# A change to a kernel

A Trainium2 kernel in raw Bass. Each change is traced through the code before it is run; then its result is given, and at the end why.

## The inputs

From the reference program:

~~~python
kernel_name = 'mk_gps_d2_gnn_r32_e562d3'
~~~

The reference program's inputs, by name, type and shape:

~~~text
x: float32 [625, 256]
src: int32 [20000]
dst: int32 [20000]
L0_gnn_W_l: float32 [256, 256]
L0_gnn_W_r: float32 [256, 256]
L0_gnn_att: float32 [4, 64]
L0_gnn_bias: float32 [256]
L0_gnn_gamma: float32 [256]
L0_gnn_beta: float32 [256]
L0_mix_ln1_g: float32 [256]
L0_mix_ln1_b: float32 [256]
L0_mix_Wx: float32 [256, 256]
L0_mix_bx: float32 [256]
L0_mix_Wq: float32 [32, 4]
L0_mix_Wk: float32 [32, 4]
L0_mix_Wv: float32 [32, 32]
L0_mix_Wo: float32 [256, 256]
L0_mix_bo: float32 [256]
L0_mix_ln2_g: float32 [256]
L0_mix_ln2_b: float32 [256]
L0_mix_W1: float32 [256, 1024]
L0_mix_b1: float32 [1024]
L0_mix_W2: float32 [1024, 256]
L0_mix_b2: float32 [256]
L0_ffn_gate_w: float32 [256, 16]
L0_ffn_gate_b: float32 [16]
L0_ffn_w1: float32 [16, 256, 512]
L0_ffn_w2: float32 [16, 256, 512]
L0_ffn_w3: float32 [16, 512, 256]
L1_gnn_Wq: float32 [256, 256]
L1_gnn_bq: float32 [256]
L1_gnn_Wk: float32 [256, 256]
L1_gnn_bk: float32 [256]
L1_gnn_Wv: float32 [256, 256]
L1_gnn_bv: float32 [256]
L1_gnn_Wskip: float32 [256, 256]
L1_gnn_bskip: float32 [256]
L1_gnn_Wgate: float32 [1, 768]
L1_gnn_bgate: float32 [1]
L1_gnn_ln_w: float32 [256]
L1_gnn_ln_b: float32 [256]
L1_gnn_prelu_a: float32 []
L1_mix_kln_weight: float32 [8, 1, 32]
L1_mix_kln_bias: float32 [8, 1, 32]
L1_mix_vln_weight: float32 [8, 1, 32]
L1_mix_vln_bias: float32 [8, 1, 32]
L1_ffn_ln1_w: float32 [256]
L1_ffn_ln2_w: float32 [256]
L1_ffn_wq: float32 [256, 256]
L1_ffn_wk: float32 [128, 256]
L1_ffn_wv: float32 [128, 256]
L1_ffn_wo: float32 [256, 256]
L1_ffn_router_w: float32 [8, 256]
L1_ffn_w1: float32 [8, 682, 256]
L1_ffn_w2: float32 [8, 256, 682]
L1_ffn_w3: float32 [8, 682, 256]
~~~

## The kernel

This version passes the check below. Parts that the changes do not touch are left out, as marked.

~~~python
from contextlib import ExitStack
import numpy as np
import concourse.bass as bass
from concourse import mybir
ALU = mybir.AluOpType
ACT = mybir.ActivationFunctionType
AX = mybir.AxisListType
F32 = mybir.dt.float32
BF16 = mybir.dt.bfloat16
F32R = mybir.dt.float32r
FP16 = mybir.dt.float16
I32 = mybir.dt.int32
U32 = mybir.dt.uint32
N, D, E = 625, 256, 20000
P, T = 125, 5
K2 = D // 128
CHUNKS = [(0, 375, (0, 1, 2)), (375, 250, (3, 4))]
H = 4
# ... lines 19 to 46 left out
CW = HALF + 1
# ... lines 48 to 52 left out
VECS = [["att", "ln1_g", "ln1_b", "bo", "ln2_g", "ln2_b", "b2", "g_bias", "g_gamma", "g_beta"],
# ... lines 54 to 56 left out
V_GATEB = len(VECS[0]) * D
V_SIZE0 = V_GATEB + NE0
V_BGATE = len(VECS[1]) * D
V_PRELU = V_BGATE + 1
V_SIZE = V_PRELU + 1
# ... lines 62 to 73 left out
SLOTS = 128
# ... lines 75 to 82 left out
UNITS1 = [TILES1[:4], TILES1[4:]]
NBLK1 = (2 * N - NE1) // SLOTS + NE1
# ... lines 85 to 102 left out
    before = 16 * SINGLE * G * (1 - which) + 8 * (j - SINGLE * G + odd * (1 - 2 * which))
    return g * (8 * G) + before
class Chain:
    def __init__(self, eng, sem, base=0):
        self.eng, self.sem, self.base, self.n = eng, sem, base, 0
    def note(self, ins):
        self.n += 1
        return ins.then_inc(self.sem, 1)
    def fence(self):
        self.eng.wait_ge(self.sem, self.base + self.n)
    def link(self, ins):
        self.note(ins)
        self.fence()
ARENA = 18436
def build(nc, x_in, src_in, dst_in, rows_in, vec0_in, vec1_in, fb_in, w0_in, w1_in, w2_in, mixw_in, exp0_in,
          exp0o_in, exp1_in, exp1o_in, exp1r_in, rope_in, out):
    ctx = ExitStack()
    with ctx:
        sems = {}
        def sem(name):
            if name not in sems:
                sems[name] = ctx.enter_context(nc.semaphore(name))
            return sems[name]
        def sb(name, shape, dt=F32):
            return ctx.enter_context(nc.sbuf_tensor(name, shape, dt))
        xl_tab = nc.dram_tensor("xl_tab", [N, D], F32).ap()
        row_tab = [nc.dram_tensor(f"row_tab{i}", [N, D], F32).ap() for i in range(2)]
# ... lines 130 to 132 left out
        vec = sb("vec", [128, V_SIZE])
# ... lines 134 to 137 left out
        ident = sb("ident", [128, 128])
# ... lines 139 to 143 left out
        x, xn, tc = (sb(n, [P, T, D]) for n in ("x", "xn", "tc"))
        tab, tde = sb("tab", [P, 2, T, D]), sb("tde", [P, 2, T, D])
        ta, tb, td, te = tab[:, 0, :, :], tab[:, 1, :, :], tde[:, 0, :, :], tde[:, 1, :, :]
        xlr = sb("xlr", [P, T, 2 * D])
        fmaps = sb("fmaps", [128, 4, K2, N])
        fa, fb_, fc, fd = (fmaps[:, i, :, :] for i in range(4))
        kvbd = sb("kvbd", [NBLK * KR, D])
        ckv = sb("ckv", [128, K2, 128])
        stats, mv, rstd = sb("stats", [P, T, 6]), sb("mv", [P, T, 2]), sb("rstd", [P, T])
# ... lines 153 to 155 left out
        lg, pr = sb("lg", [P, T, NE0]), sb("pr", [P, T, NE0])
        rsum, rinv = sb("rsum", [P, T]), sb("rinv", [P, T])
# ... lines 158 to 162 left out
        nblocks, first, upto = sb("nblocks", [P, NE0]), sb("first", [P, NE0]), sb("upto", [P, NE0])
# ... lines 164 to 168 left out
        before = sb("before", [P, P], BF16)
# ... lines 170 to 175 left out
        node_id = sb("node_id", [P, T, 2], FP16)
        topw = sb("topw", [P, T, 2])
        wstored = sb("wstored", [P, T, 2])
# ... lines 179 to 184 stand in the diff
        tiny = sb("tiny", [P, 1])
        edge_ids = sb("edge_ids", [P, 3, EC], I32)
        srci, dsti, celli = (edge_ids[:, w, :] for w in range(3))
# ... lines 188 to 236 left out
        SDENSE = [(0, 1), (5, 6), (2, 3), (4, 1), (0, 6)]
# ... lines 238 to 279 left out
        banks = [ctx.enter_context(nc.psum_tensor(f"bank{b}", [128, 512], F32)) for b in range(BANKS)]
# ... lines 281 to 289 left out
        def Vt(layer, name, width=D):
            i = VECS[layer].index(name) * D
            return vec[0:P, i:i + width]
        def W(name, k):
            o, c = WOFF[name]
            return wres[:, k, o:o + c]
# ... lines 296 to 298 left out
        def got(eng, name):
            b, n, _ = ticket[name if isinstance(name, tuple) else (name,)]
            eng.wait_ge(full[b], n)
            return banks[b], free[b]
# ... lines 303 to 306 left out
        def read_out(eng, *key):
            last = {}
            for name, (b, _, n) in ticket.items():
                if name[:len(key)] == key:
                    last[b] = max(last.get(b, 0), n)
            assert last, key
            for b, n in last.items():
                eng.wait_ge(free[b], n)
# ... lines 315 to 317 left out
        steps = [(m, h) for m in range(T) for h in range(H)]
# ... lines 319 to 337 left out
        def _(pe):
            def group(name):
                b = ring["at"] % ring["n"]
                ring["at"] += 1
                return bank_for(name, b)
# ... lines 343 to 352 left out
            def to_fm(name, src):
                for k in range(K2):
                    for c, (off, w, tiles) in enumerate(CHUNKS):
                        bank, done = group((name, k, c))
                        for t in tiles:
# ... lines 358 to 363 stand in the diff
                    for k in range(ks):
                        mm = pe.matmul(bank[0:P, 0:width], f[:, k, t * P:(t + 1) * P], rhs(k),
                                       start=(k == 0), stop=(k == ks - 1))
                    mm.then_inc(done, 1)
            def linear_fm(name, f, weights, m_tiles, ks=K2):
                for m in range(m_tiles):
                    for c, (off, w, _) in enumerate(CHUNKS):
                        bank, done = group((name, m, c))
                        for k in range(ks):
                            mm = pe.matmul(bank[:, 0:w], W(weights, k)[:, m * 128:(m + 1) * 128],
                                           f[:, k, off:off + w], start=(k == 0), stop=(k == ks - 1))
                        mm.then_inc(done, 1)
            pe.wait_ge(sem("ident"), 2)
            pe.wait_ge(sem("xn"), T)
# ... lines 378 to 570 left out
            def experts(name, nblk, units, w_in, w_out, n_out):
# ... lines 572 to 602 left out
                def output(b, s):
# ... lines 604 to 606 left out
                    flat = [x for tiles in units for x in tiles]
# ... lines 608 to 620 left out
                def combine(b, s):
                    k = b - (nblk - KEPT[name])
                    pe.wait_ge(sem(name + "_ids"), nblk)
                    pe.wait_ge(sem(name + "_xsT"), nblk)
                    pe.wait_ge(sem(name + "_ycopied"), b + 1)
                    pe.wait_ge(sem("spread"), kept_before(name) + k + 1)
                    for t in range(T):
                        pe.matmul(kept_sum(t), row_hots[:, k, t * P:(t + 1) * P], y_of(k, s), start=(k == 0),
                                  stop=True, skip_group_check=True).then_inc(sem("combined"), 1)
# ... lines 630 to 650 left out
            for c, (off, w, tiles) in enumerate(CHUNKS):
                pe.wait_ge(sem("xn"), T + tiles[-1] + 1)
# ... lines 653 to 671 left out
            pe.wait_ge(sem("xn"), 3 * T)
# ... lines 673 to 688 left out
            attend("l1", l1_scores, lambda t, h: xlr[:, t, h * HD:h * HD + VW], all_tiles)
            pe.wait_ge(sem("cmix"), 1)
            for k in range(K2):
                bank, done = group(("ckv", k))
                for t in range(T):
# ... lines 694 to 711 stand in the diff
            def l2_scores(i, m, h):
                for c, off, w, _ in chunks_upto(m + 1):
                    bank, done = group(("l2", "s", i, c))
                    pe.matmul(bank[0:P, 0:w], fq[:, h % 2, h // 2, m * P:(m + 1) * P], fc[:, 0, off:off + w],
                              start=True, stop=True).then_inc(done, 1)
            attend("l2", l2_scores, lambda t, h: td[:, t, (h // 2) * HD:(h // 2) * HD + VW], causal_tiles)
            read_out(pe, "l2", "agg")
# ... lines 719 to 726 stand in the diff
            experts("e1", NBLK1, UNITS1,
                    lambda s, q, k, m, rows: exw[:, s, (q * 2 + k) * HID1 + m * HT1:(q * 2 + k) * HID1 + m * HT1 + rows],
                    lambda s, m: exo_r[:, s, :] if m == 5 else exo[0:HT1, s, m * D:(m + 1) * D], 2)
        @block.vector
# ... lines 731 to 740 stand in the diff
                for _ in range(3):
                    own.link(v.tensor_tensor(sq, dst, dst, ALU.mult))
                    own.link(v.scalar_tensor_tensor(sq, sq, -0.5, val, ALU.mult, ALU.mult))
                    own.link(v.scalar_tensor_tensor(dst, sq, 1.5, dst, ALU.add, ALU.mult))
            def layernorm(src, dst, eps, done, stats_of=range(T)):
                for t in stats_of:
                    own.note(v.bn_stats(stats[:, t, :], src[:, t, :]))
                own.fence()
                for t in range(T):
                    own.note(v.bn_aggr(mv[:, t, :], stats[:, t, :]))
                own.fence()
                inverse_root(rstd[:, :], mv[:, :, 1], 1.0, eps)
                for t in range(T):
                    v.tensor_scalar(dst[:, t, :], src[:, t, :], mv[:, t, 0:1], rstd[:, t:t + 1], ALU.subtract,
                                    ALU.mult).then_inc(done[0], 1)
                dve.wait_ge(done[0], done[1])
            def affine(dst, layer, g, b, done):
                own.link(v.tensor_tensor(dst[:, :, :], dst[:, :, :], V(layer, g), ALU.mult))
                v.tensor_tensor(dst[:, :, :], dst[:, :, :], V(layer, b), ALU.add).then_inc(done, 1)
# ... lines 760 to 778 stand in the diff
            def row_sums(r):
                return banks[T + r][0:P, 0:len(PIECES[r]) * D]
# ... lines 781 to 793 left out
            def add_rows(g, *pieces):
                s = g % 2
                dve.wait_ge(sem(f"gathered{s}"), (g // 2 + 1) * (G * 16))
                for r in pieces:
# ... lines 798 to 801 left out
                    ins = v.tensor_tensor(piece, piece, row_sums(r), ALU.add)
                    if r < NP - 1:
                        ins.then_inc(sem("z_read"), 1)
# ... lines 805 to 826 left out
            def onehot_columns(g, s, columns):
                for j in columns:
                    at = bass.ds(g * G + j, 1)
                    v.tensor_scalar(oh_dst[s][:, j, :], iota_n[:, :], dstf[:, at], None, ALU.is_equal)
                    ins = v.tensor_scalar(oh_src[s][:, j, :], iota_n[:, 0:CW], srcf[:, at], src_step[:, at],
# ... lines 832 to 909 left out
            layernorm(x, xn, 1e-5, (sem("xn"), T))
# ... lines 911 to 922 left out
            for t in range(T):
                bank, freed = got(dve, ("lr", t))
                v.tensor_copy(xlr[:, t, :], bank[0:P, :]).then_inc(freed, 1)
# ... lines 926 to 930 left out
            v.tensor_tensor(xr_lo, xr, xr_hi.bitcast(F32), ALU.subtract).then_inc(sem("xr_parts"), 1)
            layernorm(xn, ta, 1e-5, (sem("ln"), T))
            dve.wait_ge(sem("vec0_in"), 16)
            affine(ta, 0, "ln1_g", "ln1_b", sem("mixh"))
# ... lines 935 to 961 left out
            v.tensor_tensor(q4, q4, spread(qst), ALU.subtract).then_inc(sem("qshift"), 1)
# ... lines 963 to 983 left out
            for c, (off, w, _) in enumerate(CHUNKS):
                bank, freed = got(dve, ("qkv", 1, c))
                v.tensor_copy(fb_[:, 1, off:off + w], bank[:, 0:w]).then_inc(freed, 1)
            add_rows(2, 1, 2)
            score_rows(2)
            for t in range(T):
                bank, freed = got(dve, ("attn", t))
                v.tensor_tensor(tb[:, t, :], bank[0:P, 0:D], tb[:, t, :], ALU.add).then_inc(freed, 1)
            read_out(dve, "attn")
            layernorm(tb, ta, 1e-5, (sem("ln"), 2 * T))
            dve.wait_ge(sem("vec0b_in"), 16)
            affine(ta, 0, "ln2_g", "ln2_b", sem("h2"))
# ... lines 996 to 1001 left out
            def add_mix(*tiles):
                for t in tiles:
                    bank, freed = got(dve, ("m2", t))
                    v.tensor_tensor(tb[:, t, :], bank[0:P, 0:D], tb[:, t, :], ALU.add).then_inc(freed, 1)
# ... lines 1006 to 1021 left out
            v.tensor_tensor(xl_lo, xl, xl_hi.bitcast(F32), ALU.subtract).then_inc(sem("xl_parts"), 1)
# ... lines 1023 to 1046 left out
            def normalize(name, m, guard, dst):
                cols = slice(m * H, (m + 1) * H)
                dve.wait_ge(sem(name + "_prob"), (m + 1) * H)
# ... lines 1050 to 1053 left out
                dve.wait_ge(sem(name + "_sum"), (m + 1) * H)
# ... lines 1055 to 1078 left out
            def from_banks(name, mask, scale, tiles_of):
                def take(i, m, h):
# ... lines 1081 to 1090 left out
                    else:
                        dve.sem_inc(sem(name + "_max"), 1)
                return take
            def table_maxima(m):
                dve.wait_ge(sem(f"sdense{m}"), 32 * len(PARTS))
                first, second = (sdense[q] for q in SDENSE[m])
                v.tensor_tensor(first, first, second, ALU.max).then_inc(sem("merged"), 1)
# ... lines 1098 to 1104 left out
            def average(m):
# ... lines 1106 to 1108 left out
                v.tensor_scalar(tc[:, m, :], te[:, m, :], 0.0, None, ALU.min).then_inc(sem("elu_min"), 1)
# ... lines 1110 to 1130 left out
            def norm_again(*tiles):
# ... lines 1132 to 1137 left out
                for t in tiles:
                    v.tensor_scalar(xn[:, t, :], x[:, t, :], mv[:, t, 0:1], rstd[:, t:t + 1], ALU.subtract, ALU.mult)\
                        .then_inc(sem("xn"), 1)
# ... lines 1141 to 1158 left out
            read_out(dve, "l0", "agg")
            dve.wait_ge(sem("xn"), 2 * T)
            def route(name, gate_name, ne, nblk, bias, eps):
# ... lines 1162 to 1168 stand in the diff
                    read_out(dve, gate_name, t)
                    own.link(v.max(top8[:, t, :], lg[:, t, 0:ne]))
                    own.note(v.max_index(topi[:, t, :], top8[:, t, :], lg[:, t, 0:ne]))
                own.fence()
# ... lines 1173 to 1194 left out
                v.tensor_tensor(rank[:, :, 0:ne], bank[0:P, 0:T * NE0].rearrange("p (t e) -> p t e", t=T)[:, :, 0:ne],
                                first[:, 0:ne].unsqueeze(1).to_broadcast([P, T, ne]), ALU.add).then_inc(freed, 1)
# ... lines 1197 to 1209 left out
                def shift_logits():
# ... lines 1211 to 1215 left out
                def shares():
# ... lines 1217 to 1222 left out
                    own.link(v.tensor_scalar(rsum[:, :], rsum[:, :], eps, None, ALU.add))
                    own.link(v.reciprocal(rinv[:, :], rsum[:, :]))
                    own.note(v.tensor_scalar(slot_cols[:, :], slot_at[:, :], stored_slots, None, ALU.add))
                    v.tensor_tensor(wtop[:, :, :], wtop[:, :, :], rinv[:, :].unsqueeze(2).to_broadcast([P, T, 2]),
                                    ALU.mult).then_inc(sem(name + "_routed"), 1)
                    dve.wait_ge(sem(name + "_routed"), 4)
# ... lines 1229 to 1235 stand in the diff
                    after(dve, sem(name + "_shift"), b)
                    base = FOLDS * b + (FOLDS * (NBLK0 - PLAIN) if name == "e1" else 0) - FOLDS * PLAIN
                    here = sel[:, s, :, :]
# ... lines 1239 to 1246 left out
                    def fold(k, ins):
                        ins.then_inc(sem("folds"), 1)
# ... lines 1249 to 1266 left out
                def step(b, q):
# ... lines 1268 to 1273 left out
                    for j, tiles in enumerate(units):
                        buf = j if nu == 2 else s
                        dve.wait_ge(sem(name + "_silu"), b * nu + (j + 1))
                        for i0, m0, n, rows in runs(tiles):
                            ins = v.tensor_tensor(hid[0:rows, s, m0:m0 + n, :],
# ... lines 1279 to 1281 left out
                        ins.then_inc(sem(name + "_mul"), 1)
# ... lines 1283 to 1287 left out
                def spread_rows(b):
# ... lines 1289 to 1292 left out
                    first, second = (f.rearrange("p (t n) -> p n t", t=T) for f in (row_hots[:, k, :], other_hots))
# ... lines 1294 to 1297 left out
                    first = row_hots[:, k, :]
                    v.tensor_tensor(first, first, other_hots, ALU.add).then_inc(sem("spread"), 1)
# ... lines 1300 to 1306 left out
                shift_logits()
                node_ids(0, 0)
                select(1, 1)
                node_ids(1, 1)
                select(2, 0)
# ... lines 1312 to 1317 stand in the diff
                        own.note(v.tensor_scalar(nmask[:, m, :], cnt[:, m, :], -1.0, -BIG, ALU.is_lt, ALU.mult))
                    own.fence()
# ... lines 1320 to 1322 left out
                copy_y(nblk - 1, (nblk - 1) % 2)
# ... lines 1324 to 1335 left out
            shift_logits, shares = route("e0", "gate0", NE0, NBLK0, vec[0:P, V_GATEB:V_GATEB + NE0], 0.0)
            experts("e0", NBLK0, UNITS0, shift_logits, shares, lambda t: own.note(v.bn_stats(stats[:, t, :], x[:, t, :])))
            layernorm(x, xn, 1e-5, (sem("xn"), 3 * T), stats_of=())
            from_fm("xnT2", fa)
            for c, (off, w, _) in enumerate(CHUNKS):
                bank, freed = got(dve, ("gq", 1, c))
                for rows, to in halves(1, off, w):
                    ins = v.tensor_scalar(to, bank[rows, 0:w], fbias[rows, FB_BQ + 1:FB_BQ + 2], None, ALU.add)
                ins.then_inc(freed, 1)
# ... lines 1345 to 1349 left out
            for t in range(T):
                bank, freed = got(dve, ("gvs", t))
                v.tensor_tensor(xlr[:, t, :], bank[0:P, :], Vt(1, "bv", 2 * D), ALU.add)\
# ... lines 1353 to 1365 stand in the diff
                elif i == 1:
                    own.link(v.tensor_scalar(hstat[:, 0, :], hstat[:, 0, :], 1.0 / DH, None, ALU.mult))
                    own.link(v.tensor_tensor(heads(td), heads(xn), hb(0), ALU.subtract))
                elif i == 2:
                    own.link(v.tensor_tensor(tc[:, :, :], td[:, :, :], td[:, :, :], ALU.mult))
                elif i == 3:
                    own.link(v.tensor_reduce(hstat[:, 1, :], heads(tc), AX.X, ALU.add))
                elif i == 4:
                    inverse_root(hstat[:, 2, :], hstat[:, 1, :], 1.0 / (DH - 1), 0.0)
                elif i == 5:
                    own.link(v.scalar_tensor_tensor(hstat[:, 1, :], hstat[:, 1, :], 1.0 / (DH - 1), hstat[:, 2, :],
# ... lines 1377 to 1382 stand in the diff
                    own.link(v.tensor_tensor(tc[:, :, :], td[:, :, :], V(1, "vln_w"), ALU.mult))
                elif i == 10:
                    own.link(v.tensor_tensor(tc[:, :, :], tc[:, :, :], V(1, "vln_b"), ALU.add))
                elif i == 12:
                    own.link(v.tensor_tensor(td[:, :, :], td[:, :, :], V(1, "kln_w"), ALU.mult))
# ... lines 1388 to 1442 stand in the diff
            attend("l2", from_banks("l2", lambda m, off, w: lower[:, (T - 1 - m) * P + off:(T - 1 - m) * P + off + w],
                                    HD ** -0.5, causal_tiles),
                   causal_tiles, lambda o, a: v.tensor_copy(o, a), te)
            from_fm("yT", fa)
            for t in range(T):
# ... lines 1448 to 1466 stand in the diff
                    for c, (off, w, _) in enumerate(CHUNKS):
                        bank, freed = got(act, (name, m, c))
                        a.activation(f[:, m, off:off + w], bank[:, 0:w], func, bias=fbias[:, bias + m:bias + m + 1])\
                            .then_inc(freed, 1)
            def hot_rows(g, s, late):
                act.wait_ge(sem(f"rows{s}"), g * 8 + (16 - 8 * s))
                after(act, sem("z_made"), g * NP - NP)
                for t in range(T + 1):
                    if t < T:
                        a.activation(apart[late, s][:, t, :], edge_row[late, s][0:P, :], ACT.Abs,
                                     bias=node_neg[:, t:t + 1]).then_inc(sem("apart"), 1)
                    if t > 0:
                        act.wait_ge(sem("apart"), g * T + t)
                        ins = a.activation(hot[late, s][:, t - 1, :], apart[late, s][:, t - 1, :], ACT.Relu,
                                           scale=-1.0, bias=1.0)
                ins.then_inc(sem("rows_hot"), 1)
            def read_counts(segment):
# ... lines 1484 to 1487 left out
                for m in range(T):
                    ins = a.activation(to[:, m, :], banks[m][0:P, 0:CW], ACT.Copy)
                ins.then_inc(sem("counts_read"), 1)
            def split_counts(segment):
                counts, steps = split_buffers(segment)
# ... lines 1493 to 1519 left out
            a.activation(te[:, :, 0:32], te[:, :, 0:32], ACT.Exp).then_inc(sem("qexp"), 1)
            hot_rows(2, 0, 0)
            for c, (off, w, _) in enumerate(CHUNKS):
                bank, freed = got(act, ("qkv", 0, c))
                a.activation(fb_[:, 0, off:off + w], bank[:, 0:w], ACT.Copy).then_inc(freed, 1)
# ... lines 1525 to 1536 left out
            def attend(name, tiles_of):
                def exponentials(i):
# ... lines 1539 to 1542 left out
                    a.activation(prob[:, i % 3, 0:w], masked[:, i % 3, 0:w], ACT.Exp, bias=rneg[:, i:i + 1],
                                 scale=-1.0, accum_out=rden[:, i:i + 1]).then_inc(sem(name + "_prob"), 1)
                def turned_out(i):
                    if i >= 3:
                        act.wait_ge(sem(name + "_sum"), i - 2)
                    for c, off, w, _ in chunks_upto(tiles_of(steps[i][0])):
                        bank, freed = got(act, (name, "pT", i, c))
                        a.activation(probT[:, i % 3, off:off + w], bank[0:P, 0:w], ACT.Copy).then_inc(freed, 1)
# ... lines 1551 to 1560 left out
                    return
                for i in range(len(steps) + 2):
                    if i < len(steps):
# ... lines 1564 to 1569 stand in the diff
            def shares(name, ne):
                act.wait_ge(sem(name + "_sh"), 1)
                a.activation(pr[:, :, 0:ne], lg[:, :, 0:ne], ACT.Exp).then_inc(sem(name + "_exp"), 1)
                a.activation(topw[:, :, :], topw[:, :, :], ACT.Exp).then_inc(sem(name + "_exp"), 1)
            def experts(name, nblk, units):
                nu = len(units)
                def copy_turned(b, s):
                    act.wait_ge(sem(name + "_turned"), b + 1)
                    after(act, sem(name + "_hid"), (b - 1) * nu)
                    a.activation(xsT[:, s, :, :], banks[0][:, 0:2 * SLOTS].rearrange("p (k n) -> p k n", k=K2),
                                 ACT.Copy).then_inc(sem(name + "_xsT"), 1)
                def store(b, s):
                    act.wait_ge(sem(name + "_ycopied"), b + 1)
                    act.dma_start(slot_y[bass.ds(b * SLOTS, SLOTS), :], ys[:, s, :])\
                        .then_inc(sem(f"{name}_stored{s}"), 16)
                def step(b, q):
                    s = q % 2
                    static = isinstance(b, int)
                    if static and b == 4 + (nblk - 8) // 4 * 4:
                        fetch_info()
                    if not (static and b + 1 >= nblk):
                        copy_turned(b + 1, 1 - s)
                    for j, tiles in enumerate(units):
                        buf = j if nu == 2 else s
                        act.wait_ge(sem(name + "_hid"), b * nu + (j + 1))
                        after(act, sem(name + "_mul"), b * nu + (j - 1))
                        for i0, m0, n, rows in runs(tiles):
                            ins = a.activation(silu[0:rows, buf, i0:i0 + n, :],
                                               banks[1 + buf][0:rows, i0 * SLOTS:(i0 + n) * SLOTS]
                                               .rearrange("p (m n) -> p m n", n=SLOTS), ACT.Silu)
                        ins.then_inc(sem(name + "_silu"), 1)
                    if not (static and (b == 0 or b - 1 >= nblk - KEPT[name])):
                        store(b - 1, 1 - s)
                    if static and b == 3:
                        act.wait_ge(sem(name + "_routed"), 4)
                        act.dma_start(slot_rows[0].rearrange("(p c) -> p c", p=P),
                                      slotf[:, :, :].rearrange("p j t -> p (j t)"))\
                            .then_inc(sem("x_in"), 16)
                        act.dma_start(slot_rows[1].rearrange("(p c) -> p c", p=P),
                                      wtop[:, :, :].rearrange("p t j -> p (t j)"))\
                            .then_inc(sem("x_in"), 16)
                def fetch_info():
                    act.wait_ge(sem("x_in"), 16 * len(PARTS) + 32 * (1 + int(name[1])))
                    for w in range(2):
                        act.dma_start(row_info[:, w, :], slot_rows[w].partition_broadcast(128))\
                            .then_inc(sem("wlr_in"), 16)
                copy_turned(0, 0)
                block_steps(act, nblk, step)
# ... lines 1618 to 1633 left out
            for m in range(T):
                a.activation(cnt[:, m, :], cnt[:, m, :], ACT.Ln, bias=tiny[:, :]).then_inc(sem("log_met"), 1)
# ... lines 1636 to 1641 left out
            for c, (off, w, _) in enumerate(CHUNKS):
                bank, freed = got(act, ("gq", 0, c))
                for rows, to in halves(0, off, w):
                    ins = a.activation(to, bank[rows, 0:w], ACT.Identity, bias=fbias[rows, FB_BQ:FB_BQ + 1])
# ... lines 1646 to 1658 stand in the diff
        def _(pool):
            p = nc.gpsimd
            own = Chain(pool, sem("pool_own"))
            own.note(p.memset(ident[:, :], 0.0))
# ... lines 1663 to 1666 left out
            p.affine_select(out=ident[:, :], in_=ident[:, :], compare_op=ALU.not_equal, fill=1.0, base=0,
                            pattern=[[-1, 128]], channel_multiplier=1).then_inc(sem("ident"), 2)
# ... lines 1669 to 1700 left out
            for q in range(4):
                ins = p.memset(block32[32 * q:32 * q + 32, 32 * q:32 * q + 32], 1.0)
            ins.then_inc(sem("blocks"), 1)
# ... lines 1704 to 1709 left out
            def scatter(g, b, j):
# ... lines 1711 to 1713 left out
                pool.sem_inc(sem("pool_turn"), 1)
# ... lines 1715 to 1718 left out
            def turn(g, b):
                pool.wait_ge(sem("indices"), g + 1)
                pool.wait_ge(sem("scored"), g - 1)
                pool.sem_inc(sem("pool_turn"), 1)
# ... lines 1723 to 1750 left out
            def choices(name, tab, nblk):
                def gather_rows(b, q):
                    pool.wait_ge(sem(name + "_ids"), b + 1)
                    after(pool, sem(name + "_turned"), b - 3)
                    pool.sem_inc(sem("pool_turn"), 1)
# ... lines 1756 to 1760 left out
                for s in range(2):
                    pool.wait_ge(sem(f"{name}_stored{s}"), 16 * ((nblk - KEPT[name] + 1 - s) // 2))
# ... lines 1763 to 1773 left out
        def _(sp):
# ... lines 1775 to 1800 left out
            sp.dma_start(vec[:, 0:V_FIRST], vec0_in[0:V_FIRST].partition_broadcast(128)).then_inc(sem("vec0_in"), 16)
# ... lines 1802 to 1835 left out
            sp.wait_ge(sem("l0_max"), H)
# ... lines 1837 to 1859 left out
            def store_rows(name, tab, src):
                for rows in PARTS:
                    sp.dma_start(tab.rearrange("(t p) d -> p t d", p=P)[rows], src[rows, :, :])\
                        .then_inc(sem(name + "_tab"), 16)
            sp.wait_ge(sem("xn"), 2 * T)
            store_rows("e0", row_tab[0], xn)
            expert_weights("e0", NBLK0, 1, exp0_in, [exp0o_in])
            sp.wait_ge(sem("e0_routed"), 3)
            sp.dma_start(wres[:, :, 0:W_SIZES[1]], w1_in).then_inc(sem("w1_in"), 16)
            sp.dma_start(vec[:, 0:V_SIZE], vec1_in.partition_broadcast(128)).then_inc(sem("vec1_in"), 16)
# ... lines 1870 to 1877 stand in the diff
                for rows in PARTS:
                    sp.dma_start(out[t * P:(t + 1) * P, :][rows], x[rows, t, :]).then_inc(sem("out"), 16)
            sp.wait_ge(sem("out"), T * 16 * len(PARTS))
def kernel(**inputs):
# ... lines 1882 to 1892 left out
    l1 = [a["L1_gnn_bv"], a["L1_gnn_bskip"], a["L1_gnn_Wgate"], a["L1_gnn_ln_w"], a["L1_gnn_ln_b"],
# ... lines 1894 to 1904 left out
    def expert(win, wgate, wout, rows):
        n_exp, _, hidden = win.shape
# ... lines 1907 to 1911 left out
    exp0, exp0o, _ = expert(a["L0_ffn_w1"], a["L0_ffn_w2"], a["L0_ffn_w3"], HT0)
# ... lines 1913 to 1938 left out
    for name, v in arrays.items():
        v = np.ascontiguousarray(v)
        in_map[f"in_{name}"] = v
        args.append(nc.dram_tensor(f"in_{name}", v.shape, mybir.dt.from_np(v.dtype), kind="ExternalInput").ap())
    args.append(nc.dram_tensor("out_x", (N, D), F32, kind="ExternalOutput").ap())
    build(nc, *args)
    return run_bass_kernel_spmd(nc, [in_map], core_ids=[0]).results[0]["out_x"]
~~~

## The check

Each version is built for the chip and then run in the instruction-level simulator with its race detector on. The run must end, and the outputs must be finite and agree with the reference within bounds. A version can fail by a data race, a semaphore race, a deadlock, NaN or inf, wrong values, a read of memory that it has not written, or a refusal by the build. The simulator fills memory that was never written with NaN and refuses most reads of bytes that still belong to an earlier tile. The race detector takes semaphore waits and drains, with what follows from them, as order. Queue order serves between TensorE's matmuls and transposes, except in the row-tile case below; on another engine it does not order a compute instruction's write after an earlier compute instruction's read, whatever the distance. It also counts as data races, when nothing orders them, two engines on one PSUM bank and 32-partition quadrant, reads included; two matmuls from different row tiles of one tiling mode into one bank and quadrant; and two Pool instructions in which different Q7 cores both read or both write the same 16 partitions, the cores being counted from each operand's start partition. A wait on an engine's compute instruction covers its earlier compute instructions. Most reads of SBUF or PSUM bytes last written under another tensor's name are refused, padding included.

## Change 1, to the kernel above

~~~diff
--- before.py
+++ after.py
@@ -179,6 +179,7 @@
         slot_at, slot_cols = sb("slot_at", [128, 8]), sb("slot_cols", [128, 8])
         slot_rel = sb("slot_rel", [P, 2 * T])
         ids = sb("ids", [SLOTS, 4, 1], I32)
+        twice = sb("twice", [P, 2 * T])
         gpart, gate = sb("gpart", [P, 3, T]), sb("gate", [P, T])
         rneg, rden, rrec = (sb(n, [P, T * H]) for n in ("rneg", "rden", "rrec"))
         rneg_a = sb("rneg_a", [P, T * H])
@@ -358,6 +359,14 @@
                             mm = pe.transpose(bank[:, t * P - off:t * P - off + P],
                                               src[:, t, k * 128:(k + 1) * 128], ident[0:P, 0:P])
                         mm.then_inc(done, 1)
+            def turned(name, src, c):
+                off, w, tiles = CHUNKS[c]
+                for k in range(K2):
+                    bank, done = group(name + (k,))
+                    for t in tiles:
+                        mm = pe.transpose(bank[:, t * P - off:t * P - off + P], src[:, t, k * 128:(k + 1) * 128],
+                                          ident[0:P, 0:P])
+                    mm.then_inc(done, 1)
             def linear_tm(name, f, rhs, width, ks=K2):
                 for t in range(T):
                     bank, done = group((name, t))
@@ -694,18 +703,30 @@
                     mm = pe.matmul(bank[:, 0:128], td[:, t, k * 128:(k + 1) * 128], tc[:, t, k * 128:(k + 1) * 128],
                                    start=(t == 0), stop=(t == T - 1))
                 mm.then_inc(done, 1)
-            read_out(pe, "ckv")
+            pe.wait_ge(sem("x_mixed"), 1)
+            outs = []
             for t in range(T):
                 bank, done = group(("cout", t))
+                outs.append((bank, done))
+                pe.matmul(bank[0:P, 0:D], ident[0:P, 0:P], x[:, t, :], start=True, stop=True, skip_group_check=True)
+            read_out(pe, "ckv")
+            for t, (bank, done) in enumerate(outs):
                 for k in range(K2):
                     mm = pe.matmul(bank[0:P, k * 128:(k + 1) * 128], fa[:, k, t * P:(t + 1) * P], ckv[:, k, :],
-                                   start=True, stop=True)
+                                   start=False, stop=True, skip_group_check=True)
                 mm.then_inc(done, 1)
-            pe.wait_ge(sem("ah"), 1)
-            to_fm("ahT", ta)
-            read_out(pe, "ahT")
-            for name, tiles in (("aq", K2), ("aqr", K2), ("ak", 1), ("akr", 1)):
-                linear_fm(name, fa, name, tiles)
+            for c, (off, w, tiles) in enumerate(CHUNKS):
+                pe.wait_ge(sem("ah"), tiles[-1] + 1)
+                turned(("ahT", c), ta, c)
+                for k in range(K2):
+                    read_out(pe, "ahT", c, k)
+                for name, m_tiles in (("aq", K2), ("aqr", K2), ("ak", 1), ("akr", 1)):
+                    for m in range(m_tiles):
+                        bank, done = group((name, c, m))
+                        for k in range(K2):
+                            mm = pe.matmul(bank[:, 0:w], W(name, k)[:, m * 128:(m + 1) * 128], fa[:, k, off:off + w],
+                                           start=(k == 0), stop=(k == K2 - 1))
+                        mm.then_inc(done, 1)
             linear_tm("av", fa, lambda k: W("av", k), 128)
             pe.wait_ge(sem("roped"), 10)
             read_out(pe, "av")
@@ -719,8 +740,9 @@
             to_fm("yT", te)
             read_out(pe, "yT")
             linear_tm("ao", fa, lambda k: W("ao", k), D)
-            pe.wait_ge(sem("flat"), 1)
-            to_fm("flatT", ta)
+            for c, (off, w, tiles) in enumerate(CHUNKS):
+                pe.wait_ge(sem("weighed"), tiles[-1] + 1)
+                turned(("flatT", c), ta, c)
             read_out(pe, "flatT")
             linear_tm("gate1", fa, lambda k: W("gate1", k), NE1)
             ranks("e1", NE1)
@@ -731,10 +753,14 @@
         def _(dve):
             own = Chain(dve, sem("dve_own"))
             v = nc.vector
-            def inverse_root(dst, src, times, plus):
+            def inverse_root(dst, src, times, plus, second=None):
                 n = dst.shape[1]
                 val, bits, sq = root[:, 0, 0:n], root[:, 1, 0:n], root[:, 2, 0:n]
-                own.link(v.tensor_scalar(val, src, times, plus, ALU.mult, ALU.add))
+                if second is None:
+                    own.link(v.tensor_scalar(val, src, times, plus, ALU.mult, ALU.add))
+                else:
+                    own.note(v.tensor_scalar(val[:, 0:n // 2], src, times, plus, ALU.mult, ALU.add))
+                    own.link(v.tensor_scalar(val[:, n // 2:n], src, second[0], second[1], ALU.mult, ALU.add))
                 own.link(v.tensor_scalar(bits.bitcast(I32), val.bitcast(I32), 1, None, ALU.logical_shift_right))
                 own.link(v.tensor_scalar(dst.bitcast(I32), bits.bitcast(I32), -1.0, float(0x5F3759DF), ALU.mult,
                                          ALU.add))
@@ -760,19 +786,14 @@
             def mean_square(src, junk, t):
                 own.note(v.tensor_tensor_reduce(junk[:, t, :], src[:, t, :], src[:, t, :], 1.0 / D, 0.0, ALU.mult,
                                                 ALU.add, rsum[:, t:t + 1]))
-            def mean_square_of_normed():
-                own.link(v.tensor_tensor(rsum[:, :], rstd[:, :], rstd[:, :], ALU.mult))
-                own.link(v.tensor_tensor(rsum[:, :], rsum[:, :], mv[:, :, 1], ALU.mult))
-            def rmsnorm(src, dst, weight, done):
-                inverse_root(rstd[:, :], rsum[:, :], 1.0, 1e-6)
-                for t in range(T):
-                    ins = v.scalar_tensor_tensor(dst[:, t, :], src[:, t, :], rstd[:, t:t + 1], Vt(1, weight), ALU.mult,
-                                                 ALU.mult)
-                ins.then_inc(done, 1)
             def from_fm(name, dst):
                 for c, (off, w, _) in enumerate(CHUNKS):
                     bank, freed = got(dve, (name, 1, c))
                     v.tensor_copy(dst[:, 1, off:off + w], bank[:, 0:w]).then_inc(freed, 1)
+            def chunk_from_fm(name, dst, c):
+                off, w, _ = CHUNKS[c]
+                bank, freed = got(dve, (name, c, 1))
+                v.tensor_copy(dst[:, 1, off:off + w], bank[:, 0:w]).then_inc(freed, 1)
             def copy_indices(g, b):
                 v.tensor_copy(idx_ring[:, b % 4, :, :], edge_ids[:, :, bass.ds(g * G, G)]).then_inc(sem("indices"), 1)
             att_rows = banks[T + NP - 1][0:P, D:2 * D]
@@ -1162,7 +1183,7 @@
                 for t in range(T):
                     bank, freed = got(dve, (gate_name, t))
                     if bias is None:
-                        ins = v.tensor_copy(lg[:, t, 0:ne], bank[0:P, 0:ne])
+                        ins = v.tensor_scalar(lg[:, t, 0:ne], bank[0:P, 0:ne], rstd[:, t:t + 1], None, ALU.mult)
                     else:
                         ins = v.tensor_tensor(lg[:, t, 0:ne], bank[0:P, 0:ne], bias, ALU.add)
                     ins.then_inc(freed, 1)
@@ -1229,7 +1250,7 @@
                     own.link(v.scalar_tensor_tensor(wstored[:, :, :], slotf[:, :, :].rearrange("p j t -> p t j"),
                                                     stored_slots, wtop[:, :, :], ALU.is_lt, ALU.mult))
                 return shift_logits, shares
-            def experts(name, nblk, units, shift_logits, shares, then):
+            def experts(name, nblk, units, shift_logits, shares, then, beside=None):
                 nu = len(units)
                 def select(b, s):
                     after(dve, sem(name + "_nodes"), b - 1)
@@ -1312,6 +1333,8 @@
                 shares()
                 node_ids(2, 2)
                 select(3, 1)
+                if beside is not None:
+                    beside()
                 block_steps(dve, nblk, step)
                 if name == "e0":
                     for m in range(T):
@@ -1353,13 +1376,41 @@
                     .then_inc(freed, 1)
             heads = lambda a: a[:, :, :].rearrange("p t (h c) -> p (t h) c", h=NBLK)
             hb = lambda r: hstat[:, r, :].unsqueeze(2).to_broadcast([P, T * NBLK, DH])
-            def gate_parts(t):
-                skip = xlr[:, t, D:2 * D]
-                own.link(v.tensor_tensor(ta[:, t, :], skip, te[:, t, :], ALU.subtract))
-                for j, (a, w) in enumerate(((skip, "wg_skip"), (te[:, t, :], "wg_rst"), (ta[:, t, :], "wg_diff"))):
-                    own.note(v.tensor_tensor_reduce(tb[:, t, :], a, Vt(1, w), 1.0, 0.0, ALU.mult, ALU.add,
-                                                    gpart[:, j, t:t + 1]))
-                    own.fence()
+            skip_weight, rst_weight, junk = tb[:, 0, :], tb[:, 1, :], tb[:, 2, :]
+            skip = lambda t: xlr[:, t, D:2 * D]
+            def gate_weights():
+                own.note(v.tensor_tensor(skip_weight, Vt(1, "wg_skip"), Vt(1, "wg_diff"), ALU.add))
+                own.link(v.tensor_tensor(rst_weight, Vt(1, "wg_rst"), Vt(1, "wg_diff"), ALU.subtract))
+            def gate_skip(t):
+                own.link(v.tensor_tensor_reduce(junk, skip(t), skip_weight, 1.0, 0.0, ALU.mult, ALU.add,
+                                                gpart[:, 0, t:t + 1]))
+            def gate_rest(t):
+                own.note(v.tensor_tensor(ta[:, t, :], skip(t), te[:, t, :], ALU.subtract))
+                own.link(v.tensor_tensor_reduce(junk, te[:, t, :], rst_weight, 1.0, 0.0, ALU.mult, ALU.add,
+                                                gpart[:, 1, t:t + 1]))
+            def gate_logits(a, b):
+                own.link(v.tensor_tensor(gate[:, a:b], gpart[:, 0, a:b], gpart[:, 1, a:b], ALU.add))
+                v.tensor_scalar(gate[:, a:b], gate[:, a:b], vec[0:P, V_BGATE:V_BGATE + 1], -80.0, ALU.add, ALU.max)\
+                    .then_inc(sem("glogit"), 1)
+            def gated(n, *tiles):
+                a, b = tiles[0], tiles[-1] + 1
+                dve.wait_ge(sem("gated"), n)
+                own.link(v.tensor_scalar(gate[:, a:b], gate[:, a:b], 1.0, None, ALU.add))
+                own.link(v.reciprocal(gate[:, a:b], gate[:, a:b]))
+                for t in tiles:
+                    own.note(v.scalar_tensor_tensor(te[:, t, :], ta[:, t, :], gate[:, t:t + 1], te[:, t, :], ALU.mult,
+                                                    ALU.add))
+                own.fence()
+                for t in tiles:
+                    own.note(v.bn_stats(stats[:, t, :], te[:, t, :]))
+            def centred(*tiles):
+                own.fence()
+                for t in tiles:
+                    own.note(v.bn_aggr(mv[:, t, :], stats[:, t, :]))
+                own.fence()
+                for t in tiles:
+                    own.note(v.scalar_tensor_tensor(ta[:, t, :], te[:, t, :], mv[:, t, 0:1], Vt(1, "ln_w"),
+                                                    ALU.subtract, ALU.mult))
             def beside_l1(i):
                 if i == 0:
                     own.link(v.tensor_reduce(hstat[:, 0, :], heads(xn), AX.X, ALU.add))
@@ -1377,6 +1428,8 @@
                                                     ALU.mult, ALU.mult))
                     own.link(v.tensor_scalar(hstat[:, 1, :], hstat[:, 1, :], 1e-5, None, ALU.add))
                     own.link(v.reciprocal(hstat[:, 2, :], hstat[:, 1, :]))
+                    gate_weights()
+                    gate_skip(0)
                 elif i == 6:
                     own.link(v.tensor_tensor(heads(td), heads(td), hb(2), ALU.mult))
                 elif i == 8:
@@ -1388,55 +1441,96 @@
                 elif i == 14:
                     v.tensor_tensor(td[:, :, :], td[:, :, :], V(1, "kln_b"), ALU.add).then_inc(sem("cmix"), 1)
                 elif i == 16:
-                    own.link(v.tensor_tensor(x[:, :, :], x[:, :, :], xn[:, :, :], ALU.add))
+                    v.tensor_tensor(x[:, :, :], x[:, :, :], xn[:, :, :], ALU.add).then_inc(sem("x_mixed"), 1)
+                    dve.wait_ge(sem("x_mixed"), 1)
+                elif i in (7, 15):
+                    gate_skip(1 + (i - 7) // 8)
+                elif i == 18:
+                    gate_skip(3)
+                    gate_skip(4)
+                elif i == 19:
+                    gate_rest(3)
+                    gate_logits(0, 4)
+                elif i == 21:
+                    gated(1, 0, 1, 2, 3)
                 elif i >= 9 and (i - 9) % H == 0:
-                    gate_parts((i - 9) // H)
+                    gate_rest((i - 9) // H)
             own.fence()
             attend("l1", from_banks("l1", lambda m, off, w: cnt[:, m, off:off + w], HD ** -0.5, all_tiles),
                    all_tiles, lambda o, a: v.tensor_scalar(o, a, 1e-30, None, ALU.max), te, beside_l1)
-            gate_parts(T - 1)
-            own.link(v.tensor_tensor(gate[:, :], gpart[:, 0, :], gpart[:, 1, :], ALU.add))
-            v.tensor_tensor(gate[:, :], gate[:, :], gpart[:, 2, :], ALU.add).then_inc(sem("glogit"), 1)
+            gate_rest(T - 1)
+            gate_logits(T - 1, T)
             for k in range(K2):
                 bank, freed = got(dve, ("ckv", k))
                 v.scalar_tensor_tensor(ckv[:, k, :], bank[:, 0:128], 1.0 / N, block32[:, :], ALU.mult, ALU.mult)\
                     .then_inc(freed, 1)
-            dve.wait_ge(sem("gated"), 1)
-            for t in range(T):
-                own.note(v.scalar_tensor_tensor(te[:, t, :], ta[:, t, :], gate[:, t:t + 1], te[:, t, :], ALU.mult,
-                                                ALU.add))
+            centred(0, 1, 2, 3)
+            gated(2, T - 1)
+            centred(T - 1)
             own.fence()
-            layernorm(te, ta, 1e-5, (sem("ln"), 3 * T))
-            affine(ta, 1, "ln_w", "ln_b", sem("g1"))
-            for t in range(T):
-                bank, freed = got(dve, ("cout", t))
-                v.tensor_tensor(x[:, t, :], bank[0:P, 0:D], x[:, t, :], ALU.add).then_inc(freed, 1)
-            dve.wait_ge(sem("g1"), 1)
-            own.link(v.tensor_scalar(te[:, :, :], ta[:, :, :], 0.0, vec[0:P, V_PRELU:V_PRELU + 1], ALU.min, ALU.mult))
-            own.link(v.scalar_tensor_tensor(ta[:, :, :], ta[:, :, :], 0.0, te[:, :, :], ALU.max, ALU.add))
-            read_out(dve, "cout")
-            own.link(v.tensor_tensor(x[:, :, :], x[:, :, :], ta[:, :, :], ALU.add))
-            layernorm(x, xn, 1e-5, (sem("xn"), 4 * T))
-            mean_square_of_normed()
-            rmsnorm(xn, ta, "rms1", sem("ah"))
-            from_fm("ahT", fa)
-            dve.wait_ge(sem("rope_in"), 16)
-            for name, f, tiles in (("aq", fb_, K2), ("ak", fc, 1)):
-                for m in range(tiles):
-                    for c, (off, w, _) in enumerate(CHUNKS):
-                        bank, freed = got(dve, (name, m, c))
+            inverse_root(rstd[:, :], mv[:, :, 1], 1.0, 1e-5)
+            def add_prelu(*tiles):
+                for t in tiles:
+                    own.note(v.scalar_tensor_tensor(ta[:, t, :], ta[:, t, :], rstd[:, t:t + 1], Vt(1, "ln_b"), ALU.mult,
+                                                    ALU.add))
+                own.fence()
+                for t in tiles:
+                    own.note(v.tensor_scalar(te[:, t, :], ta[:, t, :], 0.0, vec[0:P, V_PRELU:V_PRELU + 1], ALU.min,
+                                             ALU.mult))
+                    bank, freed = got(dve, ("cout", t))
+                    v.scalar_tensor_tensor(x[:, t, :], ta[:, t, :], 0.0, bank[0:P, 0:D], ALU.max, ALU.add)\
+                        .then_inc(freed, 1)
+                own.fence()
+                for t in tiles:
+                    read_out(dve, "cout", t)
+                    own.note(v.tensor_tensor(x[:, t, :], x[:, t, :], te[:, t, :], ALU.add))
+                own.fence()
+                for t in tiles:
+                    own.note(v.bn_stats(stats[:, t, :], x[:, t, :]))
+            def norm_twice(*tiles):
+                a, b, n = tiles[0], tiles[-1] + 1, len(tiles)
+                own.fence()
+                for t in tiles:
+                    own.note(v.bn_aggr(mv[:, t, :], stats[:, t, :]))
+                own.fence()
+                for t in tiles:
+                    own.note(v.scalar_tensor_tensor(ta[:, t, :], x[:, t, :], mv[:, t, 0:1], Vt(1, "rms1"), ALU.subtract,
+                                                    ALU.mult))
+                both = twice[:, 2 * a:2 * b]
+                inverse_root(both, mv[:, a:b, 1], 1.0, 1e-5, (1.0 + 1e-6, 1e-11))
+                for i, t in enumerate(tiles):
+                    v.tensor_scalar(ta[:, t, :], ta[:, t, :], both[:, n + i:n + i + 1], None, ALU.mult)\
+                        .then_inc(sem("ah"), 1)
+                for i, t in enumerate(tiles):
+                    own.note(v.tensor_scalar(xn[:, t, :], x[:, t, :], mv[:, t, 0:1], both[:, i:i + 1], ALU.subtract,
+                                             ALU.mult))
+            def roped(c):
+                off, w, _ = CHUNKS[c]
+                for name, f, m_tiles in (("aq", fb_, K2), ("ak", fc, 1)):
+                    for m in range(m_tiles):
+                        bank, freed = got(dve, (name, c, m))
                         v.tensor_tensor(f[:, m, off:off + w], bank[:, 0:w], rope[:, 0, off:off + w],
                                         ALU.mult).then_inc(freed, 1)
-                read_out(dve, name)
-                for m in range(tiles):
-                    for c, (off, w, _) in enumerate(CHUNKS):
-                        bank, freed = got(dve, (name + "r", m, c))
+                    for m in range(m_tiles):
+                        bank, freed = got(dve, (name + "r", c, m))
                         v.tensor_tensor(fd[:, m, off:off + w], bank[:, 0:w], rope[:, 1, off:off + w],
                                         ALU.mult).then_inc(freed, 1)
-                        read_out(dve, name + "r", m, c)
+                    for m in range(m_tiles):
+                        read_out(dve, name, c, m)
+                        read_out(dve, name + "r", c, m)
                         for rows, to in (halves(m, off, w) if name == "aq" else [(slice(0, 128), f[:, m, off:off + w])]):
                             v.tensor_tensor(to, f[rows, m, off:off + w], fd[rows, m, off:off + w], ALU.add)\
                                 .then_inc(sem("roped"), 1)
+                    dve.wait_ge(sem("roped"), 5 * c + (4 if name == "aq" else 5))
+            add_prelu(0, 1, 2)
+            norm_twice(0, 1, 2)
+            add_prelu(3, 4)
+            chunk_from_fm("ahT", fa, 0)
+            norm_twice(3, 4)
+            dve.wait_ge(sem("rope_in"), 16)
+            chunk_from_fm("ahT", fa, 1)
+            roped(0)
+            roped(1)
             for t in range(T):
                 bank, freed = got(dve, ("av", t))
                 v.tensor_copy(td[:, t, 0:128], bank[0:P, 0:128]).then_inc(freed, 1)
@@ -1448,19 +1542,29 @@
                 bank, freed = got(dve, ("ao", t))
                 v.tensor_tensor(tb[:, t, :], bank[0:P, 0:D], xn[:, t, :], ALU.add).then_inc(freed, 1)
                 read_out(dve, "ao", t)
+                v.tensor_tensor(ta[:, t, :], tb[:, t, :], Vt(1, "rms2"), ALU.mult).then_inc(sem("weighed"), 1)
+            mean_square(tb, td, 0)
+            chunk_from_fm("flatT", fa, 0)
+            mean_square(tb, td, 1)
+            chunk_from_fm("flatT", fa, 1)
+            for t in range(2, T):
                 mean_square(tb, td, t)
             own.fence()
-            rmsnorm(tb, ta, "rms2", sem("flat"))
-            own.link(v.tensor_tensor(x[:, :, :], x[:, :, :], tb[:, :, :], ALU.add))
-            from_fm("flatT", fa)
+            inverse_root(rstd[:, :], rsum[:, :], 1.0, 1e-6)
+            dve.sem_inc(sem("flat_root"), 1)
             shift_logits, shares = route("e1", "gate1", NE1, NBLK1, None, 1e-9)
-            experts("e1", NBLK1, UNITS1, shift_logits, shares, None)
+            experts("e1", NBLK1, UNITS1, shift_logits, shares, None,
+                    lambda: own.note(v.tensor_tensor(x[:, :, :], x[:, :, :], tb[:, :, :], ALU.add)))
         @block.scalar
         def _(act):
             a = nc.scalar
             def from_fm(name, dst):
                 for c, (off, w, _) in enumerate(CHUNKS):
                     bank, freed = got(act, (name, 0, c))
+                    a.activation(dst[:, 0, off:off + w], bank[:, 0:w], ACT.Copy).then_inc(freed, 1)
+            def chunks_from_fm(name, dst):
+                for c, (off, w, _) in enumerate(CHUNKS):
+                    bank, freed = got(act, (name, c, 0))
                     a.activation(dst[:, 0, off:off + w], bank[:, 0:w], ACT.Copy).then_inc(freed, 1)
             def biased(name, f, bias, func=ACT.Identity, tiles=(0,)):
                 for m in tiles:
@@ -1564,6 +1668,11 @@
                         exponentials(i)
                     if i >= 2:
                         turned_out(i - 2)
+                    if name == "l1" and i == len(steps):
+                        gate_exponentials(0, T - 1, 1)
+            def gate_exponentials(first, end, n):
+                act.wait_ge(sem("glogit"), n)
+                a.activation(gate[:, first:end], gate[:, first:end], ACT.Exp, scale=-1.0).then_inc(sem("gated"), 1)
             def elu_exponentials(m):
                 act.wait_ge(sem("elu_min"), m + 1)
                 a.activation(tc[:, m, :], tc[:, m, :], ACT.Exp).then_inc(sem("elu_exp"), 1)
@@ -1646,13 +1755,14 @@
                 ins.then_inc(freed, 1)
             biased("gk", fc, FB_BK)
             attend("l1", all_tiles)
-            act.wait_ge(sem("glogit"), 1)
-            a.activation(gate[:, :], gate[:, :], ACT.Sigmoid, bias=vec[0:P, V_BGATE:V_BGATE + 1])\
-                .then_inc(sem("gated"), 1)
-            from_fm("ahT", fa)
+            gate_exponentials(T - 1, T, 2)
+            chunks_from_fm("ahT", fa)
             attend("l2", causal_tiles)
             from_fm("yT", fa)
-            from_fm("flatT", fa)
+            chunks_from_fm("flatT", fa)
+            act.wait_ge(sem("flat_root"), 1)
+            for t in range(T):
+                a.activation(te[:, t, :], ta[:, t, :], ACT.Copy, scale=rstd[:, t:t + 1]).then_inc(sem("flat"), 1)
             shares("gate1", NE1)
             experts("e1", NBLK1, UNITS1)
         @block.gpsimd
@@ -1870,8 +1980,8 @@
             sp.wait_ge(sem("e0_added"), T)
             sp.dma_start(rope, rope_in).then_inc(sem("rope_in"), 16)
             read_out(sp, "l2", "agg")
-            sp.wait_ge(sem("flat"), 1)
-            store_rows("e1", row_tab[1], ta)
+            sp.wait_ge(sem("flat"), T)
+            store_rows("e1", row_tab[1], te)
             expert_weights("e1", NBLK1, 2, exp1_in, [exp1o_in, exp1r_in])
             for t in range(T):
                 sp.wait_ge(sem("e1_added"), t + 1)
~~~

### Trace

1. The diff in order.
 - SBUF: `twice` [P, 10] F32 is added, 40 bytes a partition.
 - PE: `turned` transposes one chunk into banks keyed (name, c, k). cout becomes an identity matmul of `x` plus two accumulating matmuls, behind `x_mixed`. ahT and aq/aqr/ak/akr run chunk by chunk behind `ah`. flatT runs behind `weighed`.
 - DVE helpers: `inverse_root` gains `second`; `rmsnorm` is removed; `chunk_from_fm` is added.
 - DVE route and experts: gate1 logits are scaled by `rstd`, and `beside` holds x += tb.
 - DVE gate: weights sit in `tb`, with pieces at i = 5, 7, 15, 18, 19, 21. The norm, prelu, double norm and rope are split by tiles or chunks.
 - ACT: `gate_exponentials` replaces Sigmoid, and `te` gets the scaled rows, counted by `flat`.
 - SP: stores `te` after `flat` reaches T.

2. Gate arithmetic. Is the folded weight right? skip·ws + rst·wr + (skip−rst)·wd equals skip·(ws+wd) + rst·(wr−wd), which is `gate_weights`. The bias is now added on DVE. The value is floored at −80, ACT takes exp(−z), at most about 5.5e34, and DVE forms 1/(1+e). That is the sigmoid, and it stays finite in fp32.

3. Gate trips. i=5 gives the weights and skip 0; i=7 skip 1; i=15 skip 2; i=18 skips 3 and 4. i=9, 13, 17 give rest 0, 1, 2; i=19 gives rest 3 and `gate_logits(0, 4)`. i=21 is caught by `gated(1, 0, 1, 2, 3)` before the modulo branch, so rest 3 does not run twice. `gate_rest(T - 1)` follows the loop. Every gpart column is written before it is read. `junk` is one row of tb reused, and each reduction writing it is an `own.link`, so no overlap remains. The `xlr` read at i=5 follows the link at i=0, which covers the earlier copies.

4. Is te[:, 3] ready at i=19? The old code read tile m at i = 4m+9, and i=19 is 4·3+7, two trips earlier. The call of `normalize` stands in left-out lines. Tile 3's last step is i=15, four trips before. The printed lines show ACT turning a step two trips after it. Nothing printed contradicts readiness, and this point cannot be closed fully.

5. Can ACT's new wait close a cycle? ACT at i=20 has issued exponentials 0..19 and `turned_out(18)`, then waits `glogit` ≥ 1. DVE raises it at i=19, where the maxima of step 19 and tile 3's aggregate are the latest needs, and both lie before ACT's stop. DVE's `gated` ≥ 1 wait comes at i=21, after that increment. The second pair (glogit 2, gated 2) comes after the loops on both sides. No cycle, and each semaphore has one incrementing engine in order.

6. cout. `pe.wait_ge(sem("x_mixed"), 1)` follows x += xn at i=16. The identity matmul with `start=True` covers columns 0..255 of partitions 0..124. The Trainium skill's PSUM page says it clears the whole bank's bits in the written quadrants and sets those of its columns. The two `start=False` matmuls write columns 0..127 and 128..255 of the same partitions, so they add. No other group enters that bank in between. The increment sits on the last matmul, so DVE's overwrite of x[:, t] after `got` is behind PE's read.

7. Five cout groups are open before any is finished. Two ckv groups precede them, and DVE frees those with no wait on cout. With at least five ring banks there is no cycle. The value of `ring["n"]` is left out.

8. Norm after the gate. `gated` fences its te writes before bn_stats; `centred` fences before and after bn_aggr. ta = (te−mean)·ln_w, then ·rstd + ln_b, which equals the affine norm. Prelu: x = max(ta,0) + bank, then + te, where te = min(ta,0)·slope. Only one PSUM tensor input is used, which the PSUM page permits. x is read again only after `read_out(dve, "cout", t)`, and te after the fence.

9. `norm_twice`. With r1² = 1/(v+1e-5), the second norm's root argument gives r1·r2 = 1/sqrt(v + 1e-6(v+1e-5)) = 1/sqrt(1.000001v + 1e-11), the pair passed. For tiles 0..2, n=3 and `both` is columns 0..5: 0..2 go to xn, 3..5 to ta. For tiles 3,4 it is columns 6..9. The first half of `val` is a note, the second a link, so both are complete before the shift. `ah` reaches 3, then 5, matching `tiles[-1] + 1`.

10. Rope. Keys (name, c, m) agree between PE and DVE. Increments per chunk are 4 for aq (two m, two halves) and 1 for ak, so the waits are 4, 5, 9, 10, and PE's 10 stands. `fd` is reused by ak after the wait at 4 or 9, which covers aq's reads. Chunk 1 writes to `fa` touch columns 375 on, disjoint from those chunk 0's matmuls read.

11. Bank depth here. PE issues six groups for chunk 0 (aq 0,1, aqr 0,1, ak, akr), then ahT (1,0) and (1,1). DVE runs `chunk_from_fm("ahT", fa, 1)` before `roped(0)`, so none of the six is freed before the eighth group is filled. Positions p..p+7 must be distinct: eight ring banks work, while seven or six would make (1,1) or (1,0) wait for aq's bank forever. Eight banks exist, since `banks[T + NP - 1]` with three pieces is bank 7. Whether the ring spans all of them here is set in left-out lines. This is the largest open risk.

12. flatT. ta = tb·rms2 raises `weighed` to 3 and 5. The logits multiply by rstd afterwards, equal by linearity. `rstd` comes from the mean square plus 1e-6, every operation linked, then `dve.sem_inc(sem("flat_root"), 1)`; the wait in the last link makes the increment a completion signal. ACT reads ta and rstd behind it. te was read by PE for yT, and DVE's `got` of ao, before flat_root, covers that. ACT's FIFO leads to `flat` = 5, and SP waits T before storing te. No later printed write touches te or rstd.

13. x += tb as a note in `beside`. Who orders it before the final add? PE's combine waits on `ycopied` and `spread`, both raised by later DVE instructions, and a wait on those covers the note. Whether expert buffers are views of tb stands in left-out lines; nothing printed shows it.

14. Weighing. All printed arithmetic, counts and orders close. The riskiest new access by hazard is PE's read of `x` beside DVE's rewrite, closed by `got(dve, ("cout", t))`. Unclosed are the ring depth of step 11, which would be a hang, the tile 3 timing of step 4, and whether expert buffers are views of tb, of step 13. The forecast is a pass, with deadlock as the main alternative.

Verdict before the run: it passes the check (chance of passing: 69 in 100).

### Result

The version passed the check. It also gave the right result on a Trainium2 chip.

## Why change 1 passed

A near version failed with a data race:

~~~text
RaceCondition: Single-core race (core 0)
WRITE(fmaps) without proper synchronization with prior op READ(fmaps) which is DVE instruction #1545, but this WRITE is only synchronized with DVE instructions through #1544.
Prior Instruction I-7374 : DVE TensorTensor wait:S[free5]>=26 out=[dt.float32@arena_set+1250:[[18436, 64], [1, 375]]] in=[dt.float32@fmaps_set+1250:[[5000, 64], [1, 375]], dt.float32@fmaps_set+3750:[[5000, 64], [1, 375]]] op=AluOpType.add  update:S[roped]++1
[cut]
~~~

From that version to this one:

~~~diff
--- before.py
+++ after.py
@@ -1522,4 +1522,5 @@
                             v.tensor_tensor(to, f[rows, m, off:off + w], fd[rows, m, off:off + w], ALU.add)\
                                 .then_inc(sem("roped"), 1)
+                    dve.wait_ge(sem("roped"), 5 * c + (4 if name == "aq" else 5))
             add_prelu(0, 1, 2)
             norm_twice(0, 1, 2)
@@ -1530,5 +1531,4 @@
             chunk_from_fm("ahT", fa, 1)
             roped(0)
-            dve.wait_ge(sem("roped"), 5)
             roped(1)
             for t in range(T):
~~~

The easiest place to break was the reuse of `fd` inside `roped` (hunk 12). For each chunk, the aq adds read `fd[rows, m, off:off + w]`. The ak pass then writes `fd[:, 0, off:off + w]`, the same columns on the same engine.

By the checker's stated rule, queue order on DVE does not order a write after an earlier read, so a wait is needed. `dve.wait_ge(sem("roped"), 5 * c + (4 if name == "aq" else 5))` gives it: 4 or 9 after aq's four adds, 5 or 10 after ak's one.

The near version waited only for 5, between the chunks. Its message names the read: an add of 375 columns at `fmaps_set+1250` and `+3750`. These are `fb_` and `fd` at m = 0, chunk 0. The write is cut off; it is likely the akr product into `fd`. Being synchronized "through #1544" fits `read_out`, which covers the products but not the adds after them.

Before the change, `read_out(dve, name)` stood between the plain and rotated products. For ak it waited on products issued after aq's adds, and so covered those reads. The change removed that wait. Whether the near version's race would corrupt data on the chip was not run.

The trace in hindsight. The forecast was right. Step 10 decided it: "`fd` is reused by ak after the wait at 4 or 9", which is the protection the near version lacked, though the step gave it one sentence and step 14 ranked the `x` rewrite as riskier. Steps 4, 7, 11 and 13 rested on left-out lines. The pass settles them for the simulator: tile 3's aggregate is ready and ordered at i = 19, and no bank wait closes a cycle. By step 11's count, the ring therefore spans eight banks there, positions p to p+7. No race appeared around `beside`.

To carry over. When a DVE loop is reordered by chunk and a `read_out` between two passes disappears, look for a scratch buffer that a later pass rewrites, and check that a wait covers the last instruction that read it, not only the products before it.
